# A change to a kernel

A Trainium2 kernel in raw Bass. Each change is traced through the code before it is run; then its result is given, and at the end why.

## The inputs

From the reference program:

~~~python
kernel_name = 'mk_macaron_d2_jaxref_r8_fb8bf7'
~~~

The reference program's inputs, by name, type and shape:

~~~text
L0_attn_x: float32 [1, 2048, 128]
L0_attn_qkv_w: float32 [384, 128]
L0_attn_qkv_b: float32 [384]
L0_attn_proj_w: float32 [128, 128]
L0_attn_proj_b: float32 [128]
L0_ffn_gate_w: float32 [8, 128]
L0_ffn_w1: float32 [8, 128, 128]
L0_ffn_b1: float32 [8, 128]
L0_ffn_w2: float32 [8, 128, 128]
L0_ffn_b2: float32 [8, 128]
L0_ffn_w3: float32 [8, 128, 128]
L0_ffn_b3: float32 [8, 128]
L0_ffn_sw1: float32 [256, 128]
L0_ffn_sw2: float32 [256, 128]
L0_ffn_sw3: float32 [128, 256]
L1_attn_q_w: float32 [128, 128]
L1_attn_q_b: float32 [128]
L1_attn_k_w: float32 [128, 128]
L1_attn_k_b: float32 [128]
L1_attn_v_w: float32 [128, 128]
L1_attn_v_b: float32 [128]
L1_attn_o_w: float32 [128, 128]
L1_attn_o_b: float32 [128]
L1_attn_ln1_w: float32 [128]
L1_attn_ln1_b: float32 [128]
L1_attn_ln2_w: float32 [128]
L1_attn_ln2_b: float32 [128]
L1_attn_dec_w: float32 [128, 16]
L1_attn_dec_b: float32 [16]
L1_attn_f1_w: float32 [128, 512]
L1_attn_f1_b: float32 [512]
L1_attn_f2_w: float32 [512, 128]
L1_attn_f2_b: float32 [128]
L1_ffn_w_router: float32 [128, 8]
L1_ffn_w1: float32 [8, 128, 256]
L1_ffn_w3: float32 [8, 128, 256]
L1_ffn_w2: float32 [8, 256, 128]
L1_ffn_sw1: float32 [128, 256]
L1_ffn_sw3: float32 [128, 256]
L1_ffn_sw2: float32 [256, 128]
~~~

## The kernel

This version passes the check below. Parts that the changes do not touch are left out, as marked.

~~~python
import concourse.bass as bass
from concourse import mybir
from contextlib import ExitStack
F32 = mybir.dt.float32
BF16 = mybir.dt.bfloat16
ALU = mybir.AluOpType
ACT = mybir.ActivationFunctionType
AX = mybir.AxisListType
P = 128
D = 128
T = 2048
TILES = T // P
CHUNK = 512
CHUNKS = T // CHUNK
TPC = CHUNK // P
E = 8
TOPK = 2
HID0 = 128
SH0 = 256 // P
HID1 = 256 // P
H = 16
HD = D // H
FFN = 512 // P
LN_EPS = 1e-5
DEN_EPS = 1e-6
LAM_MIN = 1e-8
GH = 4
GROUPS = H // GH
PARTS = 3
# ... lines 30 to 37 stand in the diff
    def __call__(self, instruction):
        self.count += 1
        instruction.then_inc(self.sem, 1)
        self.engine.wait_ge(self.sem, self.count)
class Machine:
    def __init__(self, nc, stack):
        self.nc, self.stack, self.calls = nc, stack, 0
        self.in_use, self.cleared, self.free = [], [], []
    def sb(self, name, shape, dt=F32, stack=None):
        return (stack or self.stack).enter_context(self.nc.sbuf_tensor(name, shape, dt))
    def sem(self, name):
        handle = self.free.pop() if self.free else self.stack.enter_context(self.nc.semaphore(f"{name}_{self.calls}"))
        self.in_use.append(handle)
        return handle
    def stage(self):
        self.calls += 1
        self.free += self.cleared
        for handle in self.in_use:
            self.nc.sync.sem_clear(handle)
        self.cleared, self.in_use = self.in_use, []
        return f"_{self.calls}"
def setup(m, w):
    nc = m.nc
    m.stage()
    loaded_x, loaded_t, loaded_w = m.sem("loaded_x"), m.sem("loaded_t"), m.sem("loaded_w")
    pool_steps, ident_ready = m.sem("pool_steps"), m.sem("ident_ready")
    turned, stored = m.sem("turned"), m.sem("stored")
    raw = [(w["L0_ffn_w1"].rearrange("e h d -> h e d"), E, m.w1T),
           (w["L0_ffn_w3"].rearrange("e h d -> h e d"), E, m.w3T),
           (w["L0_ffn_w2"].rearrange("e h d -> h e d"), E, m.w2T),
           (w["L0_ffn_sw1"].rearrange("(a p) d -> p a d", p=P), SH0, m.sw1T),
           (w["L0_ffn_sw2"].rearrange("(a p) d -> p a d", p=P), SH0, m.sw2T),
           (w["L0_ffn_sw3"].rearrange("d (a p) -> d a p", p=P), SH0, m.sw3T),
           (w["L0_attn_qkv_w"].rearrange("(a p) d -> p a d", p=P), 3, m.qkvT),
           (w["L0_attn_proj_w"].rearrange("(a p) d -> p a d", p=P), 1, m.projT)]
    n_raw = sum(n for _, n, _ in raw)
    with ExitStack() as stack:
        wraw = m.sb("wraw", [P, n_raw, D], stack=stack)
        graw = m.sb("graw", [E, D], stack=stack)
        braw = m.sb("braw", [m.bias_rows, D], stack=stack)
        block = stack.enter_context(nc.Block())
        @block.sync
        def _(sp):
            at = 0
            for src, n, _ in raw:
                sp.dma_start(wraw[:, at:at + n, :], src).then_inc(loaded_t, 16)
                at += n
            sp.dma_start(graw[:, :], w["L0_ffn_gate_w"]).then_inc(loaded_t, 16)
            at = 0
            for src, n in m.biases:
                sp.dma_start(braw[at:at + n, :], src).then_inc(loaded_t, 16)
                at += n
            sp.dma_start(m.X[:, :, :], w["L0_attn_x"][0].rearrange("(t p) d -> p t d", p=P)).then_inc(loaded_x, 16)
            sp.wait_ge(loaded_x, 16)
        @block.scalar
        def _(act):
            n = 0
            for dst, src in m.loads:
                act.dma_start(dst, src).then_inc(loaded_w, 16)
                n += 16
            act.wait_ge(loaded_w, n)
        @block.gpsimd
        def _(pool):
            step = Chain(pool, pool_steps)
            step(nc.gpsimd.memset(m.ident[:, :], 0.0))
            step(nc.gpsimd.affine_select(out=m.ident[:, :], in_=m.ident[:, :], compare_op=ALU.not_equal, fill=1.0,
                                         base=0, pattern=[[-1, P]], channel_multiplier=1))
            nc.gpsimd.tensor_copy(m.identb[:, :], m.ident[:, :]).then_inc(ident_ready, 1)
            nc.gpsimd.memset(m.neg_half[:, :], -0.5)
            nc.gpsimd.memset(m.gT[:, :], 0.0)
            step(nc.gpsimd.memset(m.below[:, :, :], 1.0))
            step(nc.gpsimd.affine_select(out=m.below[:, :, :], in_=m.below[:, :, :], compare_op=ALU.is_gt, fill=0.0,
                                         base=0, pattern=[[1, E], [-1, E]], channel_multiplier=0))
            rows = PARTS + 1
            step(nc.gpsimd.memset(m.sel_gate[:, :, :], 1.0))
            step(nc.gpsimd.memset(m.sel_mask[:, :, :], 1.0))
            step(nc.gpsimd.affine_select(out=m.sel_gate[:, :, :], in_=m.sel_gate[:, :, :], compare_op=ALU.is_ge,
                                         fill=0.0, base=0, pattern=[[-rows, E], [0, P]], channel_multiplier=1))
            step(nc.gpsimd.affine_select(out=m.sel_gate[:, :, :], in_=m.sel_gate[:, :, :], compare_op=ALU.is_ge,
                                         fill=0.0, base=PARTS - 1, pattern=[[rows, E], [0, P]], channel_multiplier=-1))
# ... lines 118 to 156 left out
def layer_norm(m, src, dst, scale=None, bias=None):
# ... lines 158 to 161 left out
    with ExitStack() as stack:
# ... lines 163 to 205 left out
        def _(act):
# ... lines 207 to 209 left out
            for c in range(CHUNKS):
                act.wait_ge(turned, c + 1)
                out = m.xT[:, c * CHUNK:(c + 1) * CHUNK]
                if scale is None:
                    nc.scalar.activation(out, m.ps[:, c, :], ACT.Copy).then_inc(stored, 1)
# ... lines 215 to 217 left out
def route(m, gate, pair):
    nc = m.nc
    tag = m.stage()
    logits_ready, shifted, exped, steps = m.sem("logits_ready"), m.sem("shifted"), m.sem("exped"), m.sem("route_steps")
    parts_ready, turned, stored = m.sem("parts_ready"), m.sem("gates_turned"), m.sem("gates_stored")
    rows = PARTS + 1
    with ExitStack() as stack:
# ... lines 225 to 243 left out
        def _(pe):
            for t in range(TILES):
                last = nc.tensor.matmul(m.ps[:, 0, t * E:(t + 1) * E], m.xT[:, t * P:(t + 1) * P], gate[:, :],
                                        start=True, stop=True)
            last.then_inc(logits_ready, 1)
            if pair:
# ... lines 250 to 255 left out
        def _(act):
            act.wait_ge(shifted, 1)
            nc.scalar.activation(ez[:, :, :], z[:, :, :], ACT.Exp).then_inc(exped, 1)
        @block.vector
        def _(dve):
# ... lines 261 to 264 left out
            dve.wait_ge(exped, 1)
# ... lines 266 to 280 left out
            if pair:
# ... lines 282 to 298 left out
def moe0(m):
# ... lines 300 to 307 left out
    with ExitStack() as stack:
# ... lines 309 to 319 left out
        def _(pe):
            with pe.Fori(0, CHUNKS) as c:
                x_c = m.xT[:, bass.ts(c, CHUNK)]
                g_c = m.gT[:, bass.ts(c, CHUNK)]
# ... lines 324 to 374 left out
        def _(act):
            with act.Fori(0, CHUNKS) as c:
# ... lines 377 to 391 left out
        def _(dve):
            with dve.Fori(0, CHUNKS) as c:
                x_c = m.xT[:, bass.ts(c, CHUNK)]
# ... lines 395 to 428 left out
                x_t = m.X[:, bass.ts(c, TPC), :].rearrange("p t d -> p (t d)")
# ... lines 430 to 432 left out
        def _(pool):
            with pool.Fori(0, CHUNKS) as c:
# ... lines 435 to 440 left out
def moe1(m):
# ... lines 442 to 447 left out
    with ExitStack() as stack:
# ... lines 449 to 452 left out
        def _(pe):
            with pe.Fori(0, CHUNKS) as c:
                x_c = m.xT[:, bass.ts(c, CHUNK)]
# ... lines 456 to 480 left out
        def _(act):
            with act.Fori(0, CHUNKS) as c:
# ... lines 483 to 489 left out
        def _(dve):
            with dve.Fori(0, CHUNKS) as c:
                x_t = m.X[:, bass.ts(c, TPC), :]
                cw = m.cw[:, bass.ts(c, TPC), :]
# ... lines 494 to 513 left out
def softmax_attention(m, w):
# ... lines 515 to 520 left out
    values = m.sb("values", [P, GROUPS, TILES, GH, VC], stack=kv_stack)
    proj, f32_ready, hi_ready, steps = m.sem("proj"), m.sem("f32_ready"), m.sem("hi_ready"), m.sem("part_steps")
    parts_ready, parts_out, v_ready, v_stored = m.sem("parts_ready"), [m.sem("parts_out0"), m.sem("parts_out1")], m.sem("v_ready"), m.sem("v_stored")
    ones_set = m.sem("ones_set")
    sides = [(0, scale, dram_q), (1, 1.0, dram_k)]
    jobs = [(s, c) for c in range(CHUNKS) for s in range(2)]
    with ExitStack() as stack:
        full = m.sb("full" + tag, [P, 2, CHUNK], stack=stack)
        rest = m.sb("rest" + tag, [P, CHUNK], stack=stack)
        part = m.sb("part" + tag, [P, 2, PARTS, CHUNK], BF16, stack=stack)
        block = stack.enter_context(nc.Block())
        @block.tensor
        def _(pe):
            for n, (s, c) in enumerate(jobs):
                if n >= 2:
                    pe.wait_ge(hi_ready, n - 1)
                nc.tensor.matmul(m.ps[:, n % 2, :], m.qkvT[:, s, :], m.xT[:, c * CHUNK:(c + 1) * CHUNK],
                                 start=True, stop=True).then_inc(proj, 1)
                if n % 2 == 1:
                    for j in range(TPC):
                        t = c * TPC + j
                        last = nc.tensor.matmul(m.ps[:, 2 + c, j * P:(j + 1) * P], m.xT[:, t * P:(t + 1) * P],
                                                m.qkvT[:, 2, :], start=True, stop=True)
                    last.then_inc(v_ready, 1)
        @block.scalar
        def _(act):
            for n, (s, c) in enumerate(jobs):
                act.wait_ge(proj, n + 1)
                if n >= 2:
                    act.wait_ge(parts_ready, n - 1)
                nc.scalar.activation(full[:, n % 2, :], m.ps[:, n % 2, :], ACT.Identity, bias=m.qk_bias[:, s:s + 1],
                                     scale=sides[s][1]).then_inc(f32_ready, 1)
                act.wait_ge(f32_ready, n + 1)
                if n >= 2:
                    act.wait_ge(parts_out[n % 2], 16 * (n // 2))
                nc.scalar.activation(part[:, n % 2, 0, :], full[:, n % 2, :], ACT.Copy).then_inc(hi_ready, 1)
        @block.vector
        def _(dve):
            step = Chain(dve, steps)
            nc.vector.memset(values[:, :, :, :, HD:VC], 1.0).then_inc(ones_set, 1)
            for n, (s, c) in enumerate(jobs):
                dve.wait_ge(hi_ready, n + 1)
                if n >= 2:
                    dve.wait_ge(parts_out[n % 2], 16 * (n // 2))
                step(nc.vector.tensor_tensor(rest[:, :], full[:, n % 2, :], part[:, n % 2, 0, :], ALU.subtract))
                step(nc.vector.tensor_copy(part[:, n % 2, 1, :], rest[:, :]))
                nc.vector.tensor_tensor(part[:, n % 2, 2, :], rest[:, :], part[:, n % 2, 1, :], ALU.subtract)\
                    .then_inc(parts_ready, 1)
                dve.wait_ge(parts_ready, n + 1)
                if n % 2 == 1:
                    dve.wait_ge(v_ready, c + 1)
                    for j in range(TPC):
                        nc.vector.tensor_tensor(
                            values[:, :, c * TPC + j, :, 0:HD],
                            m.ps[:, 2 + c, j * P:(j + 1) * P].rearrange("p (g h e) -> p g h e", h=GH, e=HD),
                            m.v_bias[:, :].rearrange("p (g h e) -> p g h e", h=GH, e=HD), ALU.add).then_inc(v_stored, 1)
        @block.sync
        def _(sp):
            for n, (s, c) in enumerate(jobs):
                sp.wait_ge(parts_ready, n + 1)
                sp.dma_start(sides[s][2][:, :, c * CHUNK:(c + 1) * CHUNK].rearrange("i p t -> p i t"),
                             part[:, n % 2, :, :]).then_inc(parts_out[n % 2], 16)
            for i in range(2):
                sp.wait_ge(parts_out[i], 16 * len(jobs) // 2)
    m.stage()
    UNITS = GROUPS * CHUNKS
    STEPS = TILES * GH
    PAIRS = STEPS // 2
    q_loaded = [m.sem(f"q_loaded{i}") for i in range(CHUNKS)]
    k1_loaded = [m.sem(f"k1_loaded{i}") for i in range(GH)]
    k2_loaded = [m.sem(f"k2_loaded{i}") for i in range(2)]
    v_loaded = [m.sem(f"v_loaded{i}") for i in range(2)]
    fixed, s1_ready, s1_used, neg_ready = m.sem("fixed"), m.sem("s1_ready"), m.sem("s1_used"), m.sem("neg_ready")
    max_turned, max_stored, max_loaded = m.sem("max_turned"), m.sem("max_stored"), m.sem("max_loaded")
    s2_ready, exped, av_done, out_ready, out_stored = (m.sem("s2_ready"), m.sem("exped"), m.sem("av_done"),
                                                       m.sem("out_ready"), m.sem("out_stored"))
    max_steps = m.sem("max_steps")
    att_stack = ExitStack()
    outs = m.sb("outs", [P, UNITS, CHUNK], stack=att_stack)
    with ExitStack() as stack:
        q = m.sb("q", [ROWS_M, CHUNKS, GH, CHUNK], BF16, stack=stack)
# ... lines 602 to 608 stand in the diff
        neg_rest = m.sb("neg_rest", [P, 2, GH, TPC], stack=stack)
# ... lines 610 to 615 stand in the diff
        query_rows = dram_q.rearrange("i (h e) t -> i e h t", e=HD)
        DMAS_Q = 16 * PARTS * PARTS
        DMAS_K = 16 * PARTS * PARTS
        def load_q(eng, g, qc):
            for i in range(PARTS):
                for j in range(PARTS):
                    r = (i * PARTS + j) * HD
                    eng.dma_start(q[r:r + HD, qc, :, :],
                                  query_rows[i, :, bass.ts(g, GH), qc * CHUNK:(qc + 1) * CHUNK]).then_inc(q_loaded[qc], 16)
        def load_k1(eng, g, h):
            for i in range(PARTS):
                for j in range(PARTS):
                    r = (i * PARTS + j) * HD
                    eng.dma_start(k1[r:r + HD, h, :], key_rows[j, :, bass.ts(g * GH + h, 1), :])\
                        .then_inc(k1_loaded[h], 16)
        def load_k2(eng, g, half):
            t = slice(half * (T // 2), (half + 1) * (T // 2))
            for i in range(PARTS):
                for j in range(PARTS):
                    r = (i * PARTS + j) * HD
                    eng.dma_start(k2[r:r + HD, :, t], key_rows[j, :, bass.ts(g, GH), t]).then_inc(k2_loaded[half], 16)
        def load_v(eng, g, half):
# ... lines 638 to 644 stand in the diff
            for h in range(GH):
                load_k1(sp, 0, h)
            load_q(sp, 0, 1)
            sp.wait_ge(fixed, 1)
# ... lines 649 to 654 stand in the diff
                    sp.dma_start(q[ROWS + i:ROWS + i + 1, qc, :, :], max_rows[i * GH:(i + 1) * GH, :])\
# ... lines 656 to 684 stand in the diff
                unit(GROUPS - 1, qc, True)
        @block.gpsimd
        def _(pool):
            nc.gpsimd.memset(k2[64:ROWS_M, :, :], 1.0).then_inc(fixed, 1)
            pool.wait_ge(fixed, 1)
            nc.gpsimd.memset(zeros[:, :], 0.0).then_inc(fixed, 1)
        @block.tensor
        def _(pe):
            def first_pass(g, qc, i):
                h, qt, kc = i // (TPC * CHUNKS), i // CHUNKS % TPC, i % CHUNKS
                if i == 0:
                    pe.wait_ge(q_loaded[qc], DMAS_Q * (g + 1))
                if qc == 0 and i % (TPC * CHUNKS) == 0:
                    pe.wait_ge(k1_loaded[h], DMAS_K * (g + 1))
                n = (g * CHUNKS + qc) * STEPS + i
                if not (isinstance(g, int) and g == 0 and qc == 0 and i < 2):
                    pe.wait_ge(s1_used, n - 1)
                nc.tensor.matmul(m.ps[:, S1B[i % 2], :], q[0:ROWS, qc, h, qt * P:(qt + 1) * P],
                                 k1[:, h, kc * CHUNK:(kc + 1) * CHUNK], start=True, stop=True).then_inc(s1_ready, 1)
            def turn_maxima(g, qc):
                pe.wait_ge(neg_ready, g * CHUNKS + (qc + 1))
                for qt in range(TPC):
# ... lines 707 to 756 stand in the diff
            with pe.Fori(1, GROUPS - 1) as g:
                for qc in range(CHUNKS):
# ... lines 759 to 766 stand in the diff
                    for pair in range(2):
                        act.wait_ge(s2_ready, u * PAIRS + (2 * kt + pair + 1))
                        if pair == 0 and not (first and kt < P_RING):
# ... lines 770 to 780 stand in the diff
                    act.wait_ge(max_loaded, 16 * PARTS * u)
                nc.scalar.activation(max_rows[:, :], m.ps[0:PARTS * GH, MXB, :].bitcast(BF16)[:, 0:CHUNK],
                                     ACT.Copy).then_inc(max_stored, 1)
            store_maxima(0, True)
            unit(0, 0, False, True)
            for qc in range(1, CHUNKS):
                unit(0, qc, False)
            with act.Fori(1, GROUPS - 1) as g:
                for qc in range(CHUNKS):
# ... lines 790 to 795 stand in the diff
                for i in range(STEPS):
                    dve.wait_ge(s1_ready, u * STEPS + (i + 1))
                    h, qt, kc = i // (TPC * CHUNKS), i // CHUNKS % TPC, i % CHUNKS
                    nc.vector.reduce_max(mx[:, h, qt, kc:kc + 1], m.ps[:, S1B[i % 2], :], AX.X).then_inc(s1_used, 1)
                dve.wait_ge(s1_used, (u + 1) * STEPS)
                nc.vector.tensor_reduce(neg[:, :, :], mx[:, :, :, :], axis=AX.X, op=ALU.max, negate=True)\
                    .then_inc(max_steps, 1)
                dve.wait_ge(max_steps, u * 5 + 1)
                if not first:
                    dve.wait_ge(max_turned, u + 0)
                out = neg_part[:, :, :, :].rearrange("p t i h -> p h t i")
                nc.vector.tensor_copy(out[:, :, :, 0], neg[:, :, :]).then_inc(max_steps, 1)
                dve.wait_ge(max_steps, u * 5 + 2)
                nc.vector.tensor_tensor(neg_rest[:, 0, :, :], neg[:, :, :], out[:, :, :, 0], ALU.subtract).then_inc(max_steps, 1)
                dve.wait_ge(max_steps, u * 5 + 3)
                nc.vector.tensor_copy(out[:, :, :, 1], neg_rest[:, 0, :, :]).then_inc(max_steps, 1)
                dve.wait_ge(max_steps, u * 5 + 4)
                nc.vector.tensor_tensor(neg_rest[:, 1, :, :], neg_rest[:, 0, :, :], out[:, :, :, 1], ALU.subtract)\
                    .then_inc(max_steps, 1)
                dve.wait_ge(max_steps, u * 5 + 5)
                nc.vector.tensor_copy(out[:, :, :, 2], neg_rest[:, 1, :, :]).then_inc(neg_ready, 1)
            maxima(0, True)
            with dve.Fori(1, UNITS) as u:
                maxima(u)
    m.stage()
    out_turned, inv_ready, att_ready, att_turned = m.sem("out_turned"), m.sem("inv_ready"), m.sem("att_ready"), m.sem("att_turned")
    attT_ready, projected, bias_added, x_updated = m.sem("attT_ready"), m.sem("projected"), m.sem("bias_added"), m.sem("x_updated")
    with ExitStack() as stack:
        inv = m.sb("inv_den", [P, TPC, GH], stack=stack)
        att = m.sb("att", [P, TILES, D], stack=stack)
        attT = m.sb("attT", [P, T], stack=stack)
        xb = m.sb("xb", [P, 2, TPC, D], stack=stack)
        block = stack.enter_context(nc.Block())
        @block.tensor
        def _(pe):
            for qc in range(CHUNKS):
                for g in range(GROUPS):
                    n = qc * GROUPS + g
                    if n >= 2:
                        pe.wait_ge(att_ready, n - 1)
                    for j in range(TPC):
                        last = nc.tensor.transpose(m.ps[:, n % 2, j * P:(j + 1) * P],
                                                   outs[:, g * CHUNKS + qc, j * P:(j + 1) * P], m.ident[:, :])
                    last.then_inc(out_turned, 1)
                pe.wait_ge(att_ready, (qc + 1) * GROUPS)
                for j in range(TPC):
                    last = nc.tensor.transpose(m.ps[:, 2 + qc % 2, j * P:(j + 1) * P], att[:, qc * TPC + j, :], m.ident[:, :])
                last.then_inc(att_turned, 1)
                pe.wait_ge(attT_ready, qc + 1)
                if qc >= 2:
                    pe.wait_ge(bias_added, qc - 1)
                for j in range(TPC):
                    t = qc * TPC + j
                    last = nc.tensor.matmul(m.ps[:, 4 + qc % 2, j * P:(j + 1) * P], attT[:, t * P:(t + 1) * P],
                                            m.projT[:, 0, :], start=True, stop=True)
                last.then_inc(projected, 1)
        @block.scalar
        def _(act):
            for qc in range(CHUNKS):
                act.wait_ge(att_turned, qc + 1)
                nc.scalar.activation(attT[:, qc * CHUNK:(qc + 1) * CHUNK], m.ps[:, 2 + qc % 2, :], ACT.Copy)\
                    .then_inc(attT_ready, 1)
        @block.vector
        def _(dve):
            for qc in range(CHUNKS):
                for g in range(GROUPS):
                    n = qc * GROUPS + g
                    dve.wait_ge(out_turned, n + 1)
                    turned = m.ps[:, n % 2, :].rearrange("p (t h r) -> p t h r", h=GH, r=32)
                    if n >= 1:
                        dve.wait_ge(att_ready, n)
                    nc.vector.reciprocal(inv[:, :, :], turned[:, :, :, HD]).then_inc(inv_ready, 1)
                    dve.wait_ge(inv_ready, n + 1)
                    dst = att[:, qc * TPC:(qc + 1) * TPC, g * GH * HD:(g + 1) * GH * HD].rearrange("p t (h e) -> p t h e", e=HD)
                    nc.vector.tensor_tensor(dst, turned[:, :, :, 0:HD],
                                            inv[:, :, :].unsqueeze(3).to_broadcast([P, TPC, GH, HD]), ALU.mult)\
                        .then_inc(att_ready, 1)
                dve.wait_ge(projected, qc + 1)
                x_t = m.X[:, qc * TPC:(qc + 1) * TPC, :]
                nc.vector.tensor_tensor(xb[:, qc % 2, :, :], m.ps[:, 4 + qc % 2, :].rearrange("p (t d) -> p t d", d=D),
# ... lines 876 to 880 left out
def decay_attention(m):
    nc = m.nc
    tag = m.stage()
    proj, clipped, exped = m.sem("proj"), m.sem("clipped"), m.sem("exped")
    steps, feat_ready = m.sem("feat_steps"), m.sem("feat_ready")
    with ExitStack() as outer:
        phi = m.sb("phi" + tag, [P, 2, T], stack=outer)
        lam = m.sb("lam" + tag, [P, T], stack=outer)
        with ExitStack() as stack:
# ... lines 890 to 898 left out
            def _(pe):
                for n, (s, c) in enumerate(jobs):
                    if n >= 4:
                        pe.wait_ge(feat_ready, n - 3)
                    nc.tensor.matmul(m.ps[:, n % 4, :], weights[s][:, :], m.xT[:, c * CHUNK:(c + 1) * CHUNK],
                                     start=True, stop=True).then_inc(proj, 1)
            @block.scalar
            def _(act):
                for n, (s, c) in enumerate(jobs):
                    if s < 2:
# ... lines 909 to 911 left out
                        nc.scalar.activation(elow[:, n % 2, :], low[:, n % 2, :], ACT.Exp).then_inc(exped, 1)
                    else:
# ... lines 914 to 916 left out
                        nc.scalar.activation(elow[:, n % 2, :], m.ps[:, n % 4, :], ACT.Exp, bias=m.neg_dec_b[:, 0:1],
                                             scale=-1.0).then_inc(exped, 1)
            @block.vector
            def _(dve):
                step = Chain(dve, steps)
                for n, (s, c) in enumerate(jobs):
                    t = slice(c * CHUNK, (c + 1) * CHUNK)
                    bank = m.ps[:, n % 4, :]
                    if s < 2:
# ... lines 926 to 929 left out
                        dve.wait_ge(exped, n + 1)
# ... lines 931 to 933 left out
                    else:
                        dve.wait_ge(exped, n + 1)
# ... lines 936 to 944 left out
        with ExitStack() as stack:
# ... lines 946 to 954 left out
            def weigh(dve, v):
                dve.wait_ge(both_ready, v + 1)
                if v >= 2:
                    dve.wait_ge(summed, v - 1)
                nc.vector.tensor_tensor(qs[:, v % 2, :], phi[:, 0, :], both[:, v % 2, :], ALU.mult).then_inc(qs_ready, 1)
            @block.tensor
            def _(pe):
                def values_of(v):
                    for c in range(CHUNKS):
                        if v >= 1:
                            pe.wait_ge(kv_ready, (v - 1) * CHUNKS + c + 1)
                        nc.tensor.matmul(m.ps[:, 4 + c, :], m.v_rep[:, v, :], m.xT[:, c * CHUNK:(c + 1) * CHUNK],
# ... lines 967 to 990 left out
            def _(dve):
# ... lines 992 to 994 left out
                for v in range(VC):
# ... lines 996 to 1010 left out
                    if v >= 1:
                        weigh(dve, v - 1)
                weigh(dve, VC - 1)
# ... lines 1014 to 1036 left out
def gelu_ffn(m):
# ... lines 1038 to 1041 left out
    with ExitStack() as stack:
# ... lines 1043 to 1047 left out
        def _(pe):
            def up(c):
                for i in range(FFN):
                    if c >= 1:
                        pe.wait_ge(hid_ready, (c - 1) * FFN + i + 1)
                    nc.tensor.matmul(m.ps[:, i, :], m.f1_w[:, i * P:(i + 1) * P], m.xT[:, c * CHUNK:(c + 1) * CHUNK],
# ... lines 1054 to 1087 left out
def store(m, out):
# ... lines 1089 to 1091 left out
    with nc.Block() as block:
        @block.sync
        def _(sp):
            sp.dma_start(out[0].rearrange("(t p) d -> p t d", p=P), m.X[:, :, :]).then_inc(stored, 16)
            sp.wait_ge(stored, 16)
def macaron(nc: bass.Bass, w, out):
    with ExitStack() as stack:
        m = Machine(nc, stack)
        m.ps = stack.enter_context(nc.psum_tensor("ps", [P, 8, CHUNK], F32))
        m.X = m.sb("X", [P, TILES, D])
        m.xn = m.sb("xn", [P, TILES, D])
        m.xT = m.sb("xT", [P, T])
# ... lines 1104 to 1231 left out
~~~

## The check

Each version is built for the chip and then run in the instruction-level simulator with its race detector on. The run must end, and the outputs must be finite and agree with the reference within bounds. A version can fail by a data race, a semaphore race, a deadlock, NaN or inf, wrong values, a read of memory that it has not written, or a refusal by the build. The simulator fills memory that was never written with NaN and refuses most reads of bytes that still belong to an earlier tile. The race detector takes semaphore waits and drains, with what follows from them, as order. Queue order serves between TensorE's matmuls and transposes, except in the row-tile case below; on another engine it does not order a compute instruction's write after an earlier compute instruction's read, whatever the distance. It also counts as data races, when nothing orders them, two engines on one PSUM bank and 32-partition quadrant, reads included; two matmuls from different row tiles of one tiling mode into one bank and quadrant; and two Pool instructions in which different Q7 cores both read or both write the same 16 partitions, the cores being counted from each operand's start partition. A wait on an engine's compute instruction covers its earlier compute instructions. Most reads of SBUF or PSUM bytes last written under another tensor's name are refused, padding included.

## Change 1, to the kernel above

~~~diff
--- before.py
+++ after.py
@@ -30,8 +30,8 @@
 ROWS = PARTS * PARTS * HD
 ROWS_M = ROWS + PARTS
 VC = HD + 1
-S1_STEPS = 56
-P_RING = 3
+LEAD = 12
+P_RING = 2
 class Chain:
     def __init__(self, engine, sem):
         self.engine, self.sem, self.count = engine, sem, 0
@@ -602,7 +602,7 @@
         k1 = m.sb("k1", [ROWS, GH, T], BF16, stack=stack)
         k2 = m.sb("k2", [ROWS_M, GH, T], BF16, stack=stack)
         v = m.sb("v", [P, TILES, GH, VC], stack=stack)
-        ex = [m.sb("ex", [P, GH, CHUNK], stack=stack)[:, :, :], m.xT[:, :].rearrange("p (h t) -> p h t", t=CHUNK),
+        ex = [m.xT[:, :].rearrange("p (h t) -> p h t", t=CHUNK),
               m.xn[:, :, :].rearrange("p (h a) d -> p h (a d)", a=TPC)]
         mx = m.sb("mx", [P, GH, TPC, CHUNKS], stack=stack)
         neg = m.sb("neg", [P, GH, TPC], stack=stack)
@@ -610,6 +610,7 @@
         neg_part = m.sb("neg_part", [P, TPC, PARTS, GH], BF16, stack=stack)
         max_rows = m.sb("max_rows", [PARTS * GH, CHUNK], BF16, stack=stack)
         zeros = m.sb("zeros", [P, CHUNK], BF16, stack=stack)
+        TURN_KT = (STEPS - LEAD) // GH + 1
         S2B, S1B, MXB, AVB = [0, 1, 2, 3], [4, 5], 6, 7
         block = stack.enter_context(nc.Block())
         key_rows = dram_k.rearrange("j (h e) t -> j e h t", e=HD)
@@ -638,7 +639,6 @@
             t = slice(half * (TILES // 2), (half + 1) * (TILES // 2))
             eng.dma_start(v[:, t, :, :], values[:, bass.ts(g, 1), t, :, :].rearrange("p g t h e -> p (g t) h e"))\
                 .then_inc(v_loaded[half], 16)
-        S1_AT = [i * S1_STEPS // STEPS for i in range(STEPS)]
         @block.sync
         def _(sp):
             load_q(sp, 0, 0)
@@ -649,6 +649,7 @@
             for half in range(2):
                 load_k2(sp, 0, half)
                 load_v(sp, 0, half)
+            load_q(sp, 0, 2)
             def load_maxima(u, qc):
                 sp.wait_ge(max_stored, u + 1)
                 for i in range(PARTS):
@@ -656,29 +657,38 @@
                         .then_inc(max_loaded, 16)
             def unit(g, qc, last):
                 u = g * CHUNKS + qc
+                load_next_q(g, qc, last)
                 if qc == CHUNKS - 2 and not last:
                     for h in range(GH):
+                        if h == GH - 1:
+                            load_maxima(u + 1, CHUNKS - 1)
                         sp.wait_ge(s1_ready, (u + 1) * STEPS + (h + 1) * STEPS // GH)
                         load_k1(sp, g + 1, h)
-                if qc == CHUNKS - 1 and not last:
-                    sp.wait_ge(s2_ready, u * PAIRS + PAIRS // 2)
-                    load_k2(sp, g + 1, 0)
-                    sp.wait_ge(av_done, u * TILES + TILES // 2)
-                    load_v(sp, g + 1, 0)
-                if not (last and qc == CHUNKS - 1):
-                    load_maxima(u + 1, (qc + 1) % CHUNKS)
-                if qc == CHUNKS - 1 and not last:
-                    sp.wait_ge(s2_ready, u * PAIRS + PAIRS)
-                    load_k2(sp, g + 1, 1)
-                    sp.wait_ge(av_done, u * TILES + TILES)
-                    load_v(sp, g + 1, 1)
-                if not (last and qc >= CHUNKS - 2):
-                    if qc < 2:
-                        load_q(sp, g, qc + 2)
-                    else:
-                        load_q(sp, g + 1, qc - 2)
+                elif qc == CHUNKS - 1 and not last:
+                    for half in range(2):
+                        if half == 1:
+                            load_maxima(u + 1, 0)
+                        sp.wait_ge(s2_ready, u * PAIRS + (half + 1) * PAIRS // 2)
+                        load_k2(sp, g + 1, half)
+                        sp.wait_ge(av_done, u * TILES + (half + 1) * TILES // 2)
+                        load_v(sp, g + 1, half)
+                elif qc < CHUNKS - 1:
+                    load_maxima(u + 1, qc + 1)
+            def load_next_q(g, qc, last):
+                if last and qc >= 1:
+                    return
+                u = g * CHUNKS + qc
+                if qc == 0:
+                    if not isinstance(g, int) or g > 0:
+                        sp.wait_ge(s2_ready, u * PAIRS)
+                    load_q(sp, g, 3)
+                else:
+                    sp.wait_ge(s2_ready, u * PAIRS)
+                    load_q(sp, g + 1, qc - 1)
             load_maxima(0, 0)
-            with sp.Fori(0, GROUPS - 1) as g:
+            for qc in range(CHUNKS):
+                unit(0, qc, False)
+            with sp.Fori(1, GROUPS - 1) as g:
                 for qc in range(CHUNKS):
                     unit(g, qc, False)
             for qc in range(CHUNKS):
@@ -707,50 +717,54 @@
                     out = m.ps[0:PARTS * GH, MXB, :].bitcast(BF16)[:, qt * P:(qt + 1) * P]
                     last = nc.tensor.transpose(out, neg_part[:, qt, :, :].rearrange("p i h -> p (i h)"), m.identb[:, :])
                 last.then_inc(max_turned, 1)
-            def weigh(g, qc, kt, first):
+            def weigh(g, qc, kt, first=False):
                 u = g * CHUNKS + qc
                 if qc == 0 and kt % (TILES // 2) == 0:
                     pe.wait_ge(v_loaded[kt // (TILES // 2)], 16 * (g + 1))
                 if kt == 0 and not first:
-                    pe.wait_ge(out_stored, u + 0)
+                    pe.wait_ge(out_stored, u)
                 pe.wait_ge(exped, u * PAIRS + (2 * kt + 2))
                 for h in range(GH):
                     last = nc.tensor.matmul(m.ps[32 * h:32 * h + VC, AVB, :], v[:, kt, h, :],
                                             ex[kt % P_RING][:, h, :], start=(kt == 0), stop=(kt == TILES - 1),
                                             skip_group_check=True)
                 last.then_inc(av_done, 1)
-                if kt == TILES - 1:
-                    pass
             def unit(g, qc, last, first=False):
                 u = g * CHUNKS + qc
-                nxt = (g, qc + 1) if qc + 1 < CHUNKS else (g + 1, 0)
-                has_next = not (last and qc == CHUNKS - 1)
+                after = [(g, qc + 1), (g, qc + 2)]
+                after = [(a, b) if b < CHUNKS else (a + 1, b - CHUNKS) for a, b in after]
+                def ahead(s):
+                    if last and (qc == CHUNKS - 1 or (qc == CHUNKS - 2 and s + LEAD >= STEPS)):
+                        return
+                    first_pass(*after[(s + LEAD) // STEPS], (s + LEAD) % STEPS)
                 pe.wait_ge(max_loaded, 16 * PARTS * (u + 1))
-                step1 = 0
                 for kt in range(TILES):
                     if qc == 0 and kt % (TILES // 2) == 0:
                         pe.wait_ge(k2_loaded[kt // (TILES // 2)], DMAS_K * (g + 1))
-                    for h in range(GH):
-                        s = kt * GH + h
-                        if h % 2 == 0 and not (first and s < GH):
-                            pe.wait_ge(exped, u * PAIRS + (s // 2 - 1))
-                        mm = nc.tensor.matmul(m.ps[:, S2B[h], :], k2[:, h, kt * P:(kt + 1) * P], q[:, qc, h, :],
-                                              start=True, stop=True)
-                        if h % 2 == 1:
-                            mm.then_inc(s2_ready, 1)
-                        while has_next and step1 < STEPS and S1_AT[step1] == s:
-                            first_pass(nxt[0], nxt[1], step1)
-                            step1 += 1
+                    for pair in range(2):
+                        if not (first and kt == 0):
+                            pe.wait_ge(exped, u * PAIRS + (2 * kt + pair - 1))
+                        for h in (2 * pair, 2 * pair + 1):
+                            mm = nc.tensor.matmul(m.ps[:, S2B[h], :], k2[:, h, kt * P:(kt + 1) * P], q[:, qc, h, :],
+                                                  start=True, stop=True)
+                        mm.then_inc(s2_ready, 1)
+                        ahead(kt * GH + pair)
+                    ahead(kt * GH + 2)
                     if kt >= 1:
                         weigh(g, qc, kt - 1, first)
-                if has_next:
-                    turn_maxima(*nxt)
-                weigh(g, qc, TILES - 1, first)
+                    elif qc >= 1:
+                        weigh(g, qc - 1, TILES - 1)
+                    elif not first:
+                        weigh(g - 1, CHUNKS - 1, TILES - 1)
+                    ahead(kt * GH + 3)
+                    if kt == TURN_KT and not (last and qc == CHUNKS - 1):
+                        turn_maxima(*after[0])
             pe.wait_ge(fixed, 2)
             nc.tensor.matmul(m.ps[:, AVB, :], zeros[:, 0:P], zeros[:, :], start=True, stop=True)
-            for i in range(STEPS):
-                first_pass(0, 0, i)
-            turn_maxima(0, 0)
+            for i in range(STEPS + LEAD):
+                first_pass(0, i // STEPS, i % STEPS)
+                if i == STEPS + 4:
+                    turn_maxima(0, 0)
             unit(0, 0, False, True)
             for qc in range(1, CHUNKS):
                 unit(0, qc, False)
@@ -759,8 +773,13 @@
                     unit(g, qc, False)
             for qc in range(CHUNKS):
                 unit(GROUPS - 1, qc, True)
+            weigh(GROUPS - 1, CHUNKS - 1, TILES - 1)
         @block.scalar
         def _(act):
+            def store_out(u):
+                act.wait_ge(av_done, (u + 1) * TILES)
+                nc.scalar.activation(outs[:, bass.ts(u, 1), :].rearrange("p u t -> p (u t)"), m.ps[:, AVB, :],
+                                     ACT.Copy).then_inc(out_stored, 1)
             def unit(g, qc, last, first=False):
                 u = g * CHUNKS + qc
                 for kt in range(TILES):
@@ -770,11 +789,10 @@
                             act.wait_ge(av_done, u * TILES + (kt - P_RING + 1))
                         nc.scalar.activation(ex[kt % P_RING][:, 2 * pair:2 * pair + 2, :],
                                              m.ps[:, 2 * pair:2 * pair + 2, :], ACT.Exp).then_inc(exped, 1)
-                if not (last and qc == CHUNKS - 1):
-                    store_maxima(u + 1, False)
-                act.wait_ge(av_done, (u + 1) * TILES)
-                nc.scalar.activation(outs[:, bass.ts(u, 1), :].rearrange("p u t -> p (u t)"), m.ps[:, AVB, :],
-                                     ACT.Copy).then_inc(out_stored, 1)
+                    if kt == 0 and not first:
+                        store_out(u - 1)
+                    if kt == TURN_KT + 1 and not (last and qc == CHUNKS - 1):
+                        store_maxima(u + 1, False)
             def store_maxima(u, first):
                 act.wait_ge(max_turned, u + 1)
                 if not first:
@@ -790,6 +808,7 @@
                     unit(g, qc, False)
             for qc in range(CHUNKS):
                 unit(GROUPS - 1, qc, True)
+            store_out(UNITS - 1)
         @block.vector
         def _(dve):
             def maxima(u, first=False):
~~~

### Trace

**Step 1. Hunks in order.**
- Constants: `S1_STEPS` goes, `LEAD = 12` arrives, `P_RING` goes 3 to 2.
- `ex`: the private [P, 4, 512] tensor goes, leaving xT and xn.
- `TURN_KT = (64 - 12)//4 + 1 = 14`; `S1_AT` goes.
- sync: `load_q(sp, 0, 2)` in the prologue; `unit` reordered; `load_next_q` added; group 0 peeled out of the Fori.
- tensor: `weigh` of kt 15 moves into the next unit; `ahead` runs the first pass 12 steps early; `turn_maxima` at kt 14; prologue of 76 steps; final `weigh`.
- scalar: `store_out(u-1)` after kt 0 of unit u; `store_maxima(u+1)` after kt 15; final `store_out`.

GROUPS = 4, UNITS = 16, STEPS = 64, PAIRS = 32.

**Step 2. First-pass index.** `first_pass(*after[(s + LEAD) // STEPS], (s + LEAD) % STEPS)`: s = 0 gives unit u+1 step 12, s = 51 gives u+1 step 63, s = 52 gives u+2 step 0, s = 63 gives u+2 step 11. Each kt calls ahead with kt*4 plus 0, 1, 2, 3, so every s occurs once. The prologue covers steps 0..63 of unit 0 and 0..11 of unit 1. The sequence is contiguous, so `n` matches the order in which s1_ready counts. For last, qc 2 stops at s = 52 and qc 3 does nothing: total 16*64.

**Step 3. Banks 4 and 5.** Step n waits `s1_used >= n - 1`, meaning the reduce of step n-2 on that bank is done. Step parity equals n parity as 64 is even. DVE, on finishing the 64 reduces of unit u, waits `max_turned, u`, the turn of u-1. For u = 1 that is the prologue turn. In the prologue the turn comes at i = 68; step 68 needs s1_used 67, hence maxima(0) complete and three reduces of maxima(1), which need no turn. At s = 52 in unit u, the PE needs unit u+1's reduces and then u+2's; DVE needs the turn of u, made at kt 14 of unit u-1. No cycle here.

**Step 4. Is bank 6 overwritten before ScalarE reads it?** `turn_maxima` has no wait on max_stored. Unit u opens with `pe.wait_ge(max_loaded, 16 * PARTS * (u + 1))`; load_maxima(u) follows `max_stored, u + 1`. So the copy for u is done before the turn of u+1 at kt 14. neg_part is guarded by DVE's max_turned wait, max_rows by `act.wait_ge(max_loaded, 16 * PARTS * u)`.

**Step 5. The two-slot ring.** Exp of kt waits `av_done, u*16 + kt - 1`: weigh kt-2, the last reader of slot kt%2, is done. At kt 0 of unit u it is u*16 - 1, weigh 14 of u-1, issued at kt 15 of that unit; both use slot 0. At kt 1 it needs u*16, weigh 15 of u-1, issued in kt 0 of the PE's unit u. For u = 0 kt 0 and 1 skip the wait on fresh slots. Pair 1 follows pair 0 on ACT with the PE's finish already known. xT and xn were read in the preceding blocks; both were already ring slots, and the change adds no other name to them.

**Step 6. Banks 0 to 3.** Pair p = 2kt+pair waits `exped, u*32 + p - 1`, i.e. exp of p-2, the same two banks. Unit 0 skips p = 0 and 1 only. Unit 1 kt 0 waits 31, then 32. Correct.

**Step 7. Bank 7, and a possible cycle through store_out.** PE unit u, kt 0: two S2 pairs, weigh(u-1, 15) waiting exped u*32. ACT: exps of kt 0, then store_out(u-1) waiting av_done u*16. PE kt 1: pairs wait exped u*32+1 and +2, both before store_out; then weigh(u, 0) waits `out_stored, u`, met by store_out(u-1), the u-th store. ACT kt 1 comes after. No cycle, and the read of bank 7 lies between the two writers. The `first` flag reaches weigh only in unit 0. At the end weigh(3, 3, 15) waits exped 512, and store_out(15) waits av_done 256.

**Step 8. q slots.** Slot 0 and 1 load at start, slot 2 in the prologue, slot 3 in unit (0,0) without a wait, onto a slot not yet read. (g+1, 0) is loaded at SP unit (g,1) after `s2_ready, u*32`, so unit (g,0) has read it; similarly slot 1 at qc 2, slot 2 at qc 3, slot 3 of g at unit (g,0) after unit (g-1,3). A PE completion covers its earlier matmuls, first passes included. Needs: first_pass(g+1,0) at unit (g,2) s = 52; (g+1,1) at (g,3); (g+1,2) at (g+1,0); (g+1,3) at (g+1,1). Every load is issued at least a unit earlier. In last, unit (3,0) loads slot 3 and the rest return. The max rows 72..74 are DMAed after max_stored, which follows the PE's turn and hence the slot's former readers.

**Step 9. SP blocked on something PE is waiting for?** Unit (g,2): k1[0..2] wait s1_ready (u+1)*64 + 16, 32, 48, reached at s = 3, 19, 35 of PE unit u. Then load_maxima(u+1, 3) blocks until ACT's kt 15; meanwhile the PE at s = 52..63 needs only (g+1,0) steps 0..11, h = 0, so k1[0]. k1[3] follows and is used at step 48 in unit (g,3).
Unit (g,3): half 0 waits s2 16 and av 8, both within unit u. Half 1 first loads maxima u+1, which lets the PE enter the next unit, then waits av_done u*16+16, which comes in that unit's kt 0. That kt 0 needs k2 half 0, already issued, and no v wait. k2 half 1 is issued before the av wait, and v half 1 is wanted only by weigh(8). This ordering is the point that could have hung, and it does not.

**Step 10. Overwriting v and k2.** v half 0 goes after weigh 0..7; the deferred weigh 15 reads half 1, protected by av_done u*16+16. k2 half h goes after s2_ready 16 or 32.

**Step 11. ACT's store_maxima at kt 15.** It waits max_turned u+2, from PE kt 14 after weigh(13); exps of kt 15 need weigh(13) and S2 of kt 15. The turn precedes those on the PE. The final unit skips both sides. The PE's next unit waits max_loaded, which comes from here with no need of that unit.

**Step 12. Semaphore uniqueness.** Each DMA batch for q, k1, k2, v, maxima starts only after the consumer has passed its wait for the previous batch: q after s2_ready of that slot's unit, k1 after s1_ready, k2 after s2_ready, v after av_done, maxima after the turn in the unit that opened with the wait. A full-batch count is always awaited. As the Trainium skill's DMA page warns, partial counts mean nothing; none is used.

**Step 13. Operands and symbols.** `weigh(g - 1, ...)` and `bass.ts(u - 1, 1)` inside Fori(1, 3) give u-1 of at least 3. SBUF shrinks by 8 KiB per partition. No new operand form appears.

**Step 14. Weighing.** No fault was found. The riskiest new access is the PE's AV write at kt 0 against ACT's late read of bank 7, closed by `pe.wait_ge(out_stored, u)`. The residual risk is a missed cycle among SP waits or a builder limit. The forecast is that the version passes.

Verdict before the run: it passes the check (chance of passing: 88 in 100).

### Result

The version passed the check.

## Why change 1 passed

A near version deadlocked:

~~~text
DeadlockException: Deadlock detected!
simulate(): machine quiescent with 7 timeline(s) still parked — deadlock:
  Core 0: PE waits for SP, SP waits for ACT, ACT waits for PE.
  The program has branches, so an instruction said to be still to come may never run.
  Core 0: PE is stuck at I-2836 (EventSemaphore, just before kernel.py:712): route_steps_4 (Sem111) is 144 and must be >= 288. SP I-1418 (DMACopy, kernel.py:630) would add 16, but comes 13 instructions after I-1404, where SP is stuck; 17 more instructions would add to it.
[cut]
~~~

From that version to this one:

~~~diff
--- before.py
+++ after.py
@@ -658,21 +658,21 @@
             def unit(g, qc, last):
                 u = g * CHUNKS + qc
-                if not (last and qc == CHUNKS - 1):
-                    load_maxima(u + 1, (qc + 1) % CHUNKS)
+                load_next_q(g, qc, last)
                 if qc == CHUNKS - 2 and not last:
                     for h in range(GH):
+                        if h == GH - 1:
+                            load_maxima(u + 1, CHUNKS - 1)
                         sp.wait_ge(s1_ready, (u + 1) * STEPS + (h + 1) * STEPS // GH)
-                        if h == 0:
-                            load_next_q(g, qc, last)
                         load_k1(sp, g + 1, h)
                 elif qc == CHUNKS - 1 and not last:
-                    load_next_q(g, qc, last)
                     for half in range(2):
+                        if half == 1:
+                            load_maxima(u + 1, 0)
                         sp.wait_ge(s2_ready, u * PAIRS + (half + 1) * PAIRS // 2)
                         load_k2(sp, g + 1, half)
                         sp.wait_ge(av_done, u * TILES + (half + 1) * TILES // 2)
                         load_v(sp, g + 1, half)
-                else:
-                    load_next_q(g, qc, last)
+                elif qc < CHUNKS - 1:
+                    load_maxima(u + 1, qc + 1)
             def load_next_q(g, qc, last):
                 if last and qc >= 1:
~~~

The fragile place is the order of SP's work in unit `(g, 2)`. `load_maxima(u + 1, CHUNKS - 1)` waits for `max_stored`, which ACT raises only after kt 15, behind the turn the PE makes at kt 14. With `LEAD = 12` the PE wants group g+1's `k1[0]` earlier: at s = 52, in kt 13, it starts `first_pass(g + 1, 0, 0)` and waits `k1_loaded[0]`.

The near version called `load_maxima` at the top of `unit`. Its PE stopped just before the first-pass matmul with a semaphore at 144 that must be 288, which is `DMAS_K * (g + 1)` for g = 1. The missing 144 come from nine `load_k1` copies of 16 each, and the copy that the message names stands behind SP's stuck instruction. That instruction is held by the `max_stored` wait: the message says that SP waits for ACT, and `max_stored` is the only semaphore in this block that SP awaits and ACT raises. ACT in turn waits for PE. The name `route_steps_4` is only the recycled handle's first name.

In the passing version `if h == GH - 1:` puts the maxima after `k1[0]` to `k1[2]`. Their `s1_ready` waits are met at s = 3, 19 and 35, all before s = 52; steps 0 to 11 need only `k1[0]`. The deciding rule comes from the code: SP executes its waits in order, so a load must not stand behind a wait that only work its own consumer does after needing that load can meet.

On a chip. No chip run of this version is shown, and a pass in the simulator leaves that open.

The trace in hindsight. Step 9 decided it: it set SP's maxima wait against the PE's need at s = 52 to 63 and found only `k1[0]` needed, issued earlier. The counts recompute, among them 76 prologue steps, 1024 first passes, and 3, 19, 35 for the `k1` waits.

Step 11 is false in "The turn precedes those on the PE": `weigh(13)` is issued in kt 14 before the turn; only the S2 matmuls of kt 15 follow it. The conclusion stands, since neither waits for ACT's store.

The result settles the doubt left in step 14 about a missed cycle among SP waits or a builder limit.

To carry over. When a change makes one engine run further ahead, check that each load it now needs earlier is not queued, on the issuing engine, behind a wait that only later work of the engine running ahead can meet.
